# A change to a kernel

A Trainium2 kernel in raw Bass. Each change is traced through the code before it is run; then its result is given, and at the end why.

## The inputs

The reference program's inputs, by name, type and shape:

~~~text
L0_attn_x: float32 [4, 512, 256]
L0_attn_wq: float32 [256, 256]
L0_attn_bq: float32 [256]
L0_attn_wk: float32 [256, 256]
L0_attn_bk: float32 [256]
L0_attn_wv: float32 [256, 256]
L0_attn_bv: float32 [256]
L0_attn_wg: float32 [256, 256]
L0_attn_bg: float32 [256]
L0_attn_wo: float32 [256, 256]
L0_attn_bo: float32 [256]
L0_attn_gn_w: float32 [256]
L0_attn_gn_b: float32 [256]
L0_attn_gamma: float32 [16]
L0_ffn_gate_kernel: float32 [256, 8]
L0_ffn_w0_kernel: float32 [8, 256, 512]
L0_ffn_w1_kernel: float32 [8, 256, 512]
L0_ffn_wo_kernel: float32 [8, 512, 256]
L0_c: float32 [4, 256]
L0_wmod: float32 [256, 1536]
~~~

## The kernel

This version passes the check below. Parts that the changes do not touch are left out, as marked.

~~~python
from contextlib import ExitStack
import concourse.bass as bass
from concourse import mybir
F32 = mybir.dt.float32
F32R = mybir.dt.float32r
I32 = mybir.dt.int32
U32 = mybir.dt.uint32
ALU = mybir.AluOpType
ACT = mybir.ActivationFunctionType
AX = mybir.AxisListType
P = 128
B, S, D = 4, 512, 256
H, DH = 16, 16
FT = D // P
HPT = H // FT
NC = S // P
NTOK = B * S
E, F = 8, 512
KF = F // P
TOPK = 2
EPS = 1e-5
COMB, TOK, BAT, ROW = D, D + E, D + E + 1, D + E + 2
META = ROW - D
REGION = NTOK + P
PAD_ROW = E * REGION
N_TILES = (NTOK * TOPK + E * (P - 1)) // P
EARLY = 9
assert EARLY <= -(-((B - 2) * S * TOPK - E * (P - 1)) // P)
WE = FT * F * 2 + KF * D
FRONT = [("hT0", "act"), ("hT1", "act"), ("q0", "act"), ("q1", "act"), ("k0", "act"), ("k1", "act"),
         ("g0", "act"), ("g1", "act"), ("v01", "dve"), ("kd01", "dve"), ("kd2", "dve"), ("v23", "dve")]
TAIL = [("st0", "dve"), ("h2T0", "act"), ("h2T1", "act"), ("st1", "dve"), ("logits", "dve"), ("st2", "dve"),
        ("rank", "dve"), ("gn", "dve"), ("wo01", "dve"), ("wo23", "dve")]
LATER = ("h2T0", "h2T1", "logits", "rank")
CREDIT = 2
class Ring:
    def __init__(self, items, banks, full, drained, later=()):
        self.names = [n for n, _ in items]
        self.who = [w for _, w in items]
        self.banks, self.full, self.drained, self.later = banks, full, drained, later
    def round(self, b, name):
        return b + 1 if name in self.later else b
    def bank(self, name):
        return self.banks[self.names.index(name) % 2]
    def filled(self, b, name):
        return self.round(b, name) * len(self.names) + (self.names.index(name) + 1)
    def drains(self, b, name):
        return self.count(self.round(b, name), self.names.index(name))
    def count(self, r, i):
        w = self.who[i]
        return self.drained[w], r * self.who.count(w) + (CREDIT + self.who[:i + 1].count(w))
    def free(self, b, name):
        i, r = self.names.index(name), self.round(b, name)
        if i >= 2:
            return self.count(r, i - 2)
        w = self.who[i - 2]
        return self.drained[w], r * self.who.count(w) + (CREDIT - (1 - i))
def adaln_block(nc, x, wq, bq, wk, bk, wv, bv, wg, bg, wo, bo, gn_w, gn_b, gamma,
                gate_k, w0, w1, wo_e, c, wmod, out):
    ctx = ExitStack()
    with ctx:
        offset = {}
        def sb(name, shape, dt=F32):
            offset[name] = nc.sbuf_base
            return ctx.enter_context(nc.sbuf_tensor(name, shape, dt))
        def sem(name):
            return ctx.enter_context(nc.semaphore(name))
        ctx.enter_context(nc.allow_non_contiguous_dma(reason="small vectors"))
        routed = nc.dram_tensor("routed", [PAD_ROW + P, ROW], F32, kind="Internal").ap()
        gb_dram = nc.dram_tensor("gb_dram", [B, D], F32, kind="Internal").ap()
        gsc_dram = nc.dram_tensor("gsc_dram", [B, 3 * D], F32, kind="Internal").ap()
# ... lines 72 to 140 left out
        def half(name, shape, place, of):
            return nc.alloc_sbuf_tensor_at(name, shape, F32R, offset=offset[place] + 4 * of)
# ... lines 143 to 153 left out
        ps = [ctx.enter_context(nc.psum_tensor(f"ps{i}", [P, 512], F32)) for i in range(8)]
# ... lines 155 to 162 left out
        def sems(names):
            return [sem(n) for n in names.split()]
# ... lines 165 to 185 left out
        rt_full, rt_dve, row_used, up0_full, up1_full, th_done, in_done, it_full, it_act, dn_full, y_done = sems(
            "rt_full rt_dve row_used up0_full up1_full th_done in_done it_full it_act dn_full y_done")
        added, added_ok, pool_passed, dve_passed, act_passed = sems("added added_ok pool_passed dve_passed act_passed")
        rt_hi, w_hi_ready, w_lo_ready = sem("rt_hi"), sems("w0_hi_ready w1_hi_ready"), sems("w0_lo_ready w1_lo_ready")
        SMALL, CONSTS = 16 * 10, 12
        N_FRONT_CHAIN, N_TAIL_CHAIN = 4, 42
        def row_loads(i, s):
            if isinstance(i, int):
                return i // 2 + 1
            return loop_loads[0] + s // 2 + 1
        def gbr_value(i, s):
            return gbr_in[s % 2], 16 * row_loads(i, s)
        loop_loads = [None]
        def run_steps(eng, step, first=0):
            loops = (N_TILES - 1 - EARLY) // 4
            for i in range(first, EARLY):
                step(i, i)
            eng.wait_ge(tab_ready, 4)
            with eng.Fori(0, loops) as j:
                loop_loads[0] = 2 * j
                for s in range(EARLY, EARLY + 4):
                    step(4 * j + s, s)
            for i in range(EARLY + 4 * loops, N_TILES + 2):
                step(i, i)
        def expert_up(e, which):
            return we[:, bass.ds(e, 1), which * FT * F:(which + 1) * FT * F].rearrange("p a n -> p (a n)")
        def early(i):
            return isinstance(i, int) and i < EARLY
        def table(i):
            return tabi[0] if early(i) else tabi[1]
        def heads(ap, pairs):
            base = [list(d) for d in ap.ap]
            return bass.AP(ap.tensor, ap.offset, [base[0], [4 * DH, pairs], [3 * DH, 2], [1, DH]])
# ... lines 219 to 225 left out
        def tail_bank(b, name):
            return ps[7] if isinstance(b, int) and b == B - 1 and name in LATER else tail.bank(name)
        def wait(eng, pair):
            eng.wait_ge(pair[0], pair[1])
        def settle(eng, pairs, passed):
            for s, v in pairs:
                eng.wait_ge(s, v)
            eng.sem_inc(passed, 1)
        def tile_of_x(i):
            return xs[:, bass.ds(i, 1), :].rearrange("p a d -> p (a d)")
        def grp(b, n):
            return b * (4 * NC) + n
        block = ctx.enter_context(nc.Block())
        @block.sync
        def _(sp):
            def load_x(b):
                sp.dma_start(xs[:, b * NC:(b + 1) * NC, :], x_v[b]).then_inc(x_in[b], 16)
            def load_expert(e):
                for o, w, k, n in we_v:
                    sp.dma_start(we[:, e, o:o + k * n].rearrange("p (k n) -> p k n", k=k),
                                 w[e].rearrange("(k p) n -> p k n", p=P)).then_inc(we_in, 16)
# ... lines 247 to 267 left out
            def store_x(b, done_sem):
                wait(sp, tail.drains(b, "wo23"))
                sp.dma_start(out_v[bass.ds(b, 1)].rearrange("b p t d -> p (b t) d"),
                             xs[:, bass.ds(b * NC, NC), :]).then_inc(done_sem, 16)
            with sp.Fori(0, B - 1) as b:
                store_x(b, x2_out)
            def load_rows(i, s):
                r = sp.value_load(table(i)[0:1, 0, bass.ds(i, 1)], min_val=0, max_val=PAD_ROW)
                sp.wait_ge(row_used, i + 1)
                sp.dma_start(rows[s % 2], routed[bass.ds(r, P), :]).then_inc(row_in[s % 2], 16)
# ... lines 278 to 302 left out
            sp.wait_ge(gb_out, 16)
            sp.wait_ge(added, 16 * N_TILES)
        @block.gpsimd
        def _(pool):
# ... lines 307 to 330 left out
            g.iota(ecol_i[:, :], [[0, 1]], base=0, channel_multiplier=1).then_inc(const_ready, 1)
            g.iota(tile_i[:, :], [[1, N_TILES]], base=0, channel_multiplier=0).then_inc(const_ready, 1)
            def power(out_, in_, n, done):
                g.tensor_tensor(out_, in_, mhalf[:, 0:n], ALU.pow).then_inc(done, 1)
            def expand_q(b, c):
                if c == 0:
                    wait(pool, front.drains(b, "q0"))
                pool.wait_ge(scored, grp(b, 4 + 4 * (c - 1) + 2))
                q = qT[:, 0, c * P:(c + 1) * P].unsqueeze(1).broadcast_to([P, HPT, P])
                m = hmask[:, :].unsqueeze(2).broadcast_to([P, HPT, P])
                g.tensor_tensor(qx[:, 0, :].rearrange("p (h n) -> p h n", h=HPT), q, m, ALU.mult).then_inc(qx_pool, 1)
            def group_power(b):
                wait(pool, tail.drains(b, "gn"))
                power(grs[:, :], gve[:, :], FT, grstd)
            def modulate(b):
                pool.wait_ge(var2, b + 1)
                power(rs2[:, :], ve2[:, :], NC, rstd2)
                hv = h2[:, :, 0:D]
                pool.wait_ge(h2n_ready, NC * b + NC)
                g.tensor_tensor(hv, hv, gsc[:, bass.ds(b, 1), 2 * D:3 * D].broadcast_to([P, NC, D]),
                                ALU.mult).then_inc(h2m_ready, 1)
                pool.wait_ge(h2m_ready, b + 1)
                g.tensor_tensor(hv, hv, gsc[:, bass.ds(b, 1), D:2 * D].broadcast_to([P, NC, D]),
                                ALU.add).then_inc(h2_ready, 1)
            def scale_wo(b):
                if not (isinstance(b, int) and b == 0):
                    settle(pool, [(tail.full, tail.filled(b - 1, "wo23"))], pool_passed)
                g.tensor_tensor(wob[:, :, :], wo_s[:, :, :], gsc[:, bass.ds(b, 1), 0:D].broadcast_to([P, FT, D]),
                                ALU.mult).then_inc(wob_ready, 1)
            def add_bias(b):
                bog = gsc[:, bass.ds(b, 1), 0:D]
                settle(pool, [(wob_ready, b + 1)], pool_passed)
                g.tensor_tensor(bog, bog, bo_bc[:, :].unsqueeze(1), ALU.mult).then_inc(bog_ready, 1)
                xb = xs[:, bass.ds(NC * b, NC), :]
                settle(pool, [(bog_ready, b + 1)], pool_passed)
                g.tensor_tensor(xb, xb, bog.broadcast_to([P, NC, D]), ALU.add).then_inc(x1_ready, 1)
            def scatter(b, tiles):
                if 0 in tiles:
                    settle(pool, [(idx_ready, b + 1), (row_ready, b + 1)], pool_passed)
                for t in tiles:
                    for k in range(TOPK):
                        g.indirect_dma_start(routed, bass.IndirectOffsetOnAxis(ap=idx[:, k, t:t + 1], axis=0),
                                             h2[:, t, :], None).then_inc(scattered, 16)
            def scatter_done(b):
                pool.wait_ge(scattered, 16 * (TOPK * NC) * b + 16 * (TOPK * NC))
                pool.sem_inc(h2_free, 1)
# ... lines 377 to 404 left out
            def fetch_gb(i, s):
                settle(pool, [(row_used, i + 3), (y_done, i + 1)], pool_passed)
                g.indirect_dma_start(gbr[s % 2], None, gb_dram, bass.IndirectOffsetOnAxis(
                    ap=meta[s % 4][:, BAT - D:BAT - D + 1].bitcast(I32), axis=0)).then_inc(gbr_in[s % 2], 16)
            def weights_lo(i, s):
                e = pool.value_load(table(i)[0:1, 1, bass.ds(i, 1)], min_val=0, max_val=E - 1)
                pool.wait_ge(w_hi_ready[1], i + (1 - EARLY))
                g.tensor_tensor(w_lo[1], expert_up(e, 1), w_hi[1].bitcast(F32), ALU.subtract)\
                    .then_inc(w_lo_ready[1], 1)
            def add_rows(i, s, first=False, last=False):
                if not last:
                    fetch_gb(i + 1, s + 1)
                if not first:
                    pool.wait_ge(added, 16 * i)
                    pool.sem_inc(added_ok, 1)
                settle(pool, [(y_done, i + 3)], pool_passed)
                g.indirect_dma_start(out, bass.IndirectOffsetOnAxis(
                    ap=meta[s % 4][:, TOK - D:TOK - D + 1].bitcast(I32), axis=0), ey[s % 2], None,
                    compute_op=ALU.add).then_inc(added, 16)
                if not (isinstance(i, int) and not EARLY <= i + 3 < N_TILES):
                    weights_lo(i + 3, s + 3)
            group_power(B - 1)
            pool.sem_inc(added_ok, 4)
            pool.wait_ge(gb_out, 16)
            pool.wait_ge(x2_out, 16 * (B - 1))
            fetch_gb(0, 0)
            pool.wait_ge(prod_ready, 2 * B)
            g.memset(tmpl, 0.0).then_inc(tmpl_zero, 1)
            pool.wait_ge(tmpl_zero, 1)
            g.iota(tmpl[:, TOK:TOK + 1].bitcast(I32), [[0, 1]], base=NTOK, channel_multiplier=1).then_inc(tmpl_ready, 1)
            modulate(B - 1)
            for i in range(EARLY):
                add_rows(i, i, first=i == 0)
                if 2 <= i < 2 + NC:
                    scatter(B - 1, (i - 2,))
                if i == EARLY - 4:
                    pool.wait_ge(tab_ready, 4)
            pool.wait_ge(x2_last, 16)
            loops = (N_TILES - 3 - EARLY) // 4
            with pool.Fori(0, loops) as j:
                for s in range(EARLY, EARLY + 4):
# ... lines 446 to 449 left out
        def _(act):
# ... lines 451 to 461 left out
            def normed(b):
                for t in range(NC):
                    i = NC * b + t
                    a.activation(xn[:, t, :], tile_of_x(i), ACT.Identity, scale=rs1[:, bass.ds(i, 1)],
                                 bias=nmr1[:, bass.ds(i, 1)]).then_inc(xn_ready, 1)
            def features(b):
                for ft in range(FT):
                    act.wait_ge(front.full, front.filled(b, f"hT{ft}"))
                    a.activation(hT[:, ft, :], front.bank(f"hT{ft}")[:, :], ACT.Identity,
                                 scale=ca1T[:, ft, bass.ds(b, 1)], bias=saT[:, ft, bass.ds(b, 1)])\
                        .then_inc(front.drained["act"], 1)
            def bias(b, n, dst, vec, tiles=range(FT)):
                for ft in tiles:
                    act.wait_ge(front.full, front.filled(b, f"{n}{ft}"))
                    a.activation(dst[:, ft, :], front.bank(f"{n}{ft}")[:, :], ACT.Identity,
                                 bias=vec[:, ft:ft + 1]).then_inc(front.drained["act"], 1)
            def gate(b):
                for ft in range(FT):
                    act.wait_ge(front.full, front.filled(b, f"g{ft}"))
                    a.activation(z[:, ft, :], front.bank(f"g{ft}")[:, :], ACT.Identity,
                                 bias=bg_s[:, ft:ft + 1]).then_inc(z_ready, 1)
                    a.activation(th[:, ft, :], front.bank(f"g{ft}")[:, :], ACT.Tanh, scale=0.5,
                                 bias=bgh_s[:, ft:ft + 1]).then_inc(front.drained["act"], 1)
            def expand_q(b, c):
                if c == 0:
                    wait(act, front.drains(b, "q1"))
                act.wait_ge(scored, grp(b, 4 + 4 * (c - 1) + 4))
                for h in range(HPT):
                    a.activation(qx[:, 1, h * P:(h + 1) * P], qT[:, 1, c * P:(c + 1) * P], ACT.Copy,
                                 scale=hmask[:, h:h + 1]).then_inc(qx_act, 1)
            def group_normed(b):
                act.wait_ge(gn_ab, b + 1)
                for ft in range(FT):
                    a.activation(ro[:, ft, :], ret[ft][:, :], ACT.Identity, scale=gA[:, ft:ft + 1],
                                 bias=gB[:, ft:ft + 1]).then_inc(ro_ready, 1)
            def h2_features(b):
                for ft in range(FT):
                    act.wait_ge(tail.full, tail.filled(b, f"h2T{ft}"))
                    a.copy(h2T[:, ft, :], tail_bank(b, f"h2T{ft}")[:, :]).then_inc(tail.drained["act"], 1)
            def top_tanh(b):
                act.wait_ge(vd_ready, b + 1)
                a.activation(vt[:, :], vd[:, :], ACT.Tanh, scale=0.5).then_inc(vt_ready, 1)
# ... lines 504 to 540 left out
            def turn_back(i, s):
                act.wait_ge(it_full, i + 3)
                act.wait_ge(dn_full, i + 1)
                a.copy(eit[s % 2], ps[5][:, :].rearrange("p (k n) -> p k n", k=KF)).then_inc(it_act, 1)
            def tanh_part(i, s):
                act.wait_ge(up0_full, i + 1)
                act.wait_ge(in_done, 2 * i + 2)
                a.activation(eth[s % 2], up_ps[s % 2][0][:, :], ACT.Tanh, scale=0.5).then_inc(th_done, 1)
            def weights_hi(i, s, which):
                if isinstance(i, int) and i == EARLY:
                    act.wait_ge(tab_ready, 4)
                    act.wait_ge(we_in, 16 * 3 * E)
                e = act.value_load(table(i)[0:1, 1, bass.ds(i, 1)], min_val=0, max_val=E - 1)
                if not (isinstance(i, int) and i == EARLY):
                    settle(act, [((up0_full, up1_full)[which], i)], act_passed)
                a.copy(w_hi[which], expert_up(e, which)).then_inc(w_hi_ready[which], 1)
            def act_step(i, s):
                if not (isinstance(i, int) and not 0 <= i - 1 < N_TILES):
                    turn_back(i - 1, s - 1)
                if not (isinstance(i, int) and i >= N_TILES):
                    tanh_part(i, s)
                if not (isinstance(i, int) and not EARLY <= i + 1 < N_TILES):
                    for which in range(2):
                        weights_hi(i + 1, s + 1, which)
# ... lines 565 to 573 left out
        def _(dve):
            v = nc.vector
            class Chain:
                def __init__(self, s, per):
                    self.s, self.per, self.k = s, per, 0
                def start(self, b):
                    self.b, self.k = b, 0
                def inc(self, ins):
                    ins.then_inc(self.s, 1)
                    self.k += 1
                def value(self):
                    return self.s, self.b * self.per + self.k
                def wait(self):
                    dve.wait_ge(*self.value())
                def link(self, ins):
                    self.inc(ins)
                    self.wait()
                def end(self):
                    assert self.k == self.per, (self.s, self.k)
# ... lines 593 to 607 left out
            v.tensor_copy(siluT[:, :, :], ps[4][:, 0:FT * B].rearrange("p (k b) -> p k b", k=FT))\
                .then_inc(silu_ready, 1)
            def norm_stats(chain, first, n, tiles, st, mv, ve, ready, between=None):
                for t in range(n):
                    chain.inc(v.bn_stats(st[:, tiles + t, :], tile_of_x(first + t)))
# ... lines 613 to 625 left out
            def shift(tiles, n):
                v.scalar_tensor_tensor(out=nmr1[:, tiles:tiles + n], in0=mv1[:, tiles:tiles + n, 0], scalar=-1.0,
                                       in1=rs1[:, tiles:tiles + n], op0=ALU.mult, op1=ALU.mult).then_inc(shift1, 1)
# ... lines 629 to 670 left out
            def first_stats(b):
                dve.wait_ge(x_in[b], 16)
                norm_stats(ln1, b * NC, NC, b * NC, st1, mv1, ve1, var1)
            def decay_q(b):
                for ft in range(FT):
                    wait(dve, front.drains(b, f"q{ft}"))
                    v.tensor_tensor(qd[:, ft, :].rearrange("p (c n) -> p c n", c=NC),
                                    qT[:, ft, :].rearrange("p (c n) -> p c n", c=NC),
                                    qdec[:, ft, 0:P].unsqueeze(1).broadcast_to([P, NC, P]),
                                    ALU.mult).then_inc(qd_ready, 1)
            def gates(b):
                for ft in range(FT):
                    wait(dve, front.drains(b, f"g{ft}"))
                    zv = z[:, ft, :]
                    fr.inc(v.scalar_tensor_tensor(out=zv, in0=th[:, ft, :], scalar=1.0, in1=zv,
                                                  op0=ALU.add, op1=ALU.mult))
            def rows_v(b, n, t0):
                dve.wait_ge(front.full, front.filled(b, n))
                for t in range(2):
                    ins = v.tensor_tensor(heads(vx[:, t0 + t, :], H // 2),
                                          front.bank(n)[:, t * D:(t + 1) * D].rearrange("p (j q d) -> p j q d", q=2, d=DH),
                                          bv_bc[:, :].rearrange("p (j q d) -> p j q d", q=2, d=DH), ALU.add)
                    if t:
                        ins.then_inc(front.drained["dve"], 1)
                    else:
                        fr.inc(ins)
            def rows_k(b):
                for n, c0, m in (("kd01", 0, 2), ("kd2", 2, 1)):
                    dve.wait_ge(front.full, front.filled(b, n))
                    v.tensor_tensor(kd[:, c0:c0 + m, :].rearrange("p c (h d) -> p c h d", d=DH),
                                    front.bank(n)[:, 0:m * D].rearrange("p (c h d) -> p c h d", c=m, d=DH),
                                    kdec[:, :].unsqueeze(1).unsqueeze(3).broadcast_to([P, m, H, DH]),
                                    ALU.mult).then_inc(front.drained["dve"], 1)
            def chunk_dve(b, c, between={}):
                if c < NC - 1:
                    n = f"st{c}"
                    dve.wait_ge(tail.full, tail.filled(b, n))
                    if c == 2 and isinstance(b, int) and b == 0:
                        dve.sem_inc(tail.drained["dve"], 1)
# ... lines 710 to 721 left out
                for g in range(4):
# ... lines 723 to 725 left out
                    v.tensor_tensor(sm[:, g, :], sc[n % 2][:, :],
                                    dmask[:, 4 * g:4 * g + 4, :].rearrange("p h n -> p (h n)"),
                                    ALU.mult).then_inc(masked, 1)
                    for step in between.get(g, ()):
                        step()
            def group_norm(b, between=None):
                tl.start(b)
                settle(dve, [(pv_done, grp(b, 4 * NC) + 4)], dve_passed)
                for ft in range(FT):
                    tl.inc(v.bn_stats(gst[:, ft, :], ret[ft][:, :]))
                settle(dve, [tl.value()], dve_passed)
                tl.inc(v.bn_aggr(gmv[:, 0, :], gst[:, 0, :]))
                v.bn_aggr(gmv[:, 1, :], gst[:, 1, :]).then_inc(gn_stat, 1)
                dve.wait_ge(gn_full, b + 1)
                gb_ = tail.bank("gn")
                tl.link(v.tensor_copy(gav[:, :, :], gb_[:, 0:2 * FT].rearrange("p (k m) -> p k m", k=FT)))
                tl.link(v.tensor_tensor(gd[:, :], gmv[:, :, 0], gav[:, :, 0], ALU.subtract))
                v.tensor_tensor(gd2[:, :], gd[:, :], gd[:, :], ALU.mult).then_inc(gn_dev, 1)
                dve.wait_ge(tail.full, tail.filled(b, "gn"))
                v.scalar_tensor_tensor(out=gve[:, :], in0=gb_[:, 8:8 + FT], scalar=EPS, in1=gav[:, :, 1],
                                       op0=ALU.add, op1=ALU.add).then_inc(tail.drained["dve"], 1)
                if between is not None:
                    between()
                dve.wait_ge(grstd, b + 1)
                tl.link(v.scalar_tensor_tensor(out=gA[:, :], in0=grs[:, :], scalar=0.5, in1=gnw_s[:, :],
                                               op0=ALU.mult, op1=ALU.mult))
                tl.link(v.tensor_tensor(gt[:, :], gav[:, :, 0], gA[:, :], ALU.mult))
                v.tensor_tensor(gB[:, :], gnb_s[:, :], gt[:, :], ALU.subtract).then_inc(gn_ab, 1)
            def gated(b):
                for ft in range(FT):
                    dve.wait_ge(ro_ready, 2 * b + (2 + ft + 1))
                    v.tensor_tensor(ro[:, ft, :], ro[:, ft, :],
                                    z[:, ft, :],
                                    ALU.mult).then_inc(prod_ready, 1)
            def attention_out(b):
                dve.wait_ge(x1_ready, b + 1)
                for n, t0 in (("wo01", 0), ("wo23", 2)):
                    dve.wait_ge(tail.full, tail.filled(b, n))
                    att = tail.bank(n)[:, :].rearrange("p (t d) -> p t d", t=2)
                    xv = xs[:, bass.ds(NC * b + t0, 2), :]
                    v.tensor_tensor(xv, xv, att, ALU.add).then_inc(tail.drained["dve"], 1)
            def second_stats(b, between=None):
                settle(dve, [tail.drains(b, "wo23")], dve_passed)
                norm_stats(tl, NC * b, NC, 0, st2, mv2, ve2, var2, between)
            def second_norm(b):
                dve.wait_ge(rstd2, b + 1)
                dve.wait_ge(h2_free, b + 1)
                for t in range(NC):
                    v.tensor_scalar(h2[:, t, 0:D], tile_of_x(NC * b + t), mv2[:, t, 0:1], rs2[:, t:t + 1],
                                    ALU.subtract, ALU.mult).then_inc(h2n_ready, 1)
            def take_logits(b):
                dve.wait_ge(tail.full, tail.filled(b, "logits"))
                v.tensor_copy(lg[:, :, :], tail_bank(b, "logits")[:, 0:NC * E].rearrange("p (t e) -> p t e", e=E))\
                    .then_inc(tail.drained["dve"], 1)
            def choose_top(b):
                settle(dve, [tail.drains(b, "logits")], dve_passed)
                for t in range(NC):
                    tl.inc(v.max(mx[:, t, :], lg[:, t, :]))
                tl.wait()
                v.tensor_tensor(vd[:, :], mx[:, :, 0], mx[:, :, 1], ALU.subtract).then_inc(vd_ready, 1)
            def choose_places(b):
                for t in range(NC):
                    tl.inc(v.max_index(ix[:, t, :], mx[:, t, :], lg[:, t, :]))
                tl.wait()
                tl.link(v.tensor_copy(ixf[:, :, :], ix[:, :, 0:TOPK]))
                for k in range(TOPK):
                    tl.inc(v.tensor_tensor(oh[:, k, :, :], erow[:, :].unsqueeze(1).broadcast_to([P, NC, E]),
                                           ixf[:, :, k:k + 1].broadcast_to([P, NC, E]), ALU.is_equal))
                tl.wait()
                v.tensor_tensor(msk[:, :, :], oh[:, 0, :, :], oh[:, 1, :, :], ALU.add).then_inc(msk_ready, 1)
# ... lines 796 to 810 left out
            def places(b):
                dve.wait_ge(tail.full, tail.filled(b, "rank"))
                rk = tail_bank(b, "rank")
                tl.inc(v.tensor_copy(carry_early[:, :], carry[:, 0, :]))
                for t in range(NC):
                    tl.link(v.tensor_tensor(carry[:, t + 1, :], carry[:, t, :],
                                            rk[:, 64 + E * t:64 + E * t + E], ALU.add))
                v.tensor_tensor(pos[:, :, :], rk[:, 0:NC * E].rearrange("p (t e) -> p t e", e=E),
                                carry[:, 0:NC, :], ALU.add).then_inc(tail.drained["dve"], 1)
            def rows_of_tokens(b):
                wait(dve, tail.drains(b, "rank"))
                tl.link(v.tensor_tensor(pos[:, :, :], pos[:, :, :], ebase[:, :].unsqueeze(1).broadcast_to([P, NC, E]), ALU.add))
                for k in range(TOPK):
                    tl.inc(v.tensor_tensor(posk[:, k, :, :], oh[:, k, :, :], pos[:, :, :], ALU.mult))
                tl.wait()
                tl.link(v.tensor_reduce(posf[:, :, :], posk[:, :, :, :], AX.X, ALU.add))
                v.tensor_copy(idx[:, :, :], posf[:, :, :]).then_inc(idx_ready, 1)
                tl.link(v.tensor_copy(carry[:, 0, :], carry[:, NC, :]))
                tl.end()
# ... lines 830 to 872 left out
            def tiles_of_experts(rnd):
                if rnd:
                    tb.link(v.tensor_tensor(padr[:, :], carry[0:1, 0, :], ebase[0:1, :], ALU.add))
                    v.tensor_copy(padi[:, :], padr[:, :]).then_inc(pad_ready, 1)
                else:
                    tb.link(v.memset(done[:, :], 0.0))
                    v.tensor_scalar(base0[:, :], ecol[:, :], float(REGION), float(-PAD_ROW), ALU.mult, ALU.add)\
                        .then_inc(pad_early, 1)
            def tiles_before(rnd):
                dve.wait_ge(table_pe, 3 * rnd + 1)
                tb.link(v.tensor_scalar(cnti[:, :], table_ps[0:E, 0:1], float(P - 1) * rnd, None, ALU.add))
                tb.link(v.tensor_scalar(cnti[:, :], cnti[:, :], 7, None, ALU.logical_shift_right))
                tb.link(v.tensor_copy(tlf[:, :], cnti[:, :]))
                v.tensor_tensor(tls[:, :], tlf[:, :], done[:, :], ALU.subtract).then_inc(tls_ready, 1)
# ... lines 887 to 905 left out
            def table_rows(rnd):
                dve.wait_ge(table_pe, 3 * rnd + 3)
                if rnd:
                    tb.link(v.tensor_copy(tabi[1][:, :, 0:EARLY], tabi[0][:, :, 0:EARLY]))
                lo, hi = (EARLY, N_TILES) if rnd else (0, EARLY)
                v.tensor_scalar(tabi[rnd][:, 0, lo:hi], table_ps[0:1, 128 + lo:128 + hi], float(PAD_ROW), None,
                                ALU.add).then_inc(tab_ready, 1)
                v.tensor_copy(tabi[rnd][:, 1, lo:hi], table_ps[0:1, 128 + N_TILES + lo:128 + N_TILES + hi])\
                    .then_inc(tab_ready, 1)
                dve.wait_ge(tab_ready, 2 * rnd + 2)
            def take_rows(i, s):
                dve.wait_ge(rt_full, i + 1)
                turned = ps[4][:, 0:D].rearrange("p (k n) -> p k n", k=FT)
                if early(i):
                    v.tensor_copy(rT[s % 2], turned).then_inc(rt_dve, 1)
                else:
                    v.tensor_copy(rT_hi[s % 2], turned).then_inc(rt_hi, 1)
                    dve.wait_ge(rt_hi, i + (1 - EARLY))
                    v.tensor_tensor(rT_lo[s % 2], turned, rT_hi[s % 2].bitcast(F32), ALU.subtract).then_inc(rt_dve, 1)
                dve.wait_ge(added_ok, i + 1)
                v.tensor_copy(meta[s % 4][:, :].bitcast(I32), rows[s % 2][:, D:ROW].bitcast(I32)).then_inc(row_used, 1)
            def silu_mul(i, s):
                dve.wait_ge(th_done, i + 1)
                v.scalar_tensor_tensor(out=eth[s % 2], in0=eth[s % 2], scalar=1.0, in1=up_ps[s % 2][0][:, :],
                                       op0=ALU.add, op1=ALU.mult).then_inc(in_done, 1)
            def hidden(i, s):
                dve.wait_ge(up1_full, i + 1)
                dve.wait_ge(in_done, 2 * i + 5)
                dve.wait_ge(it_full, i + 1)
                v.tensor_tensor(ein[s % 2], eth[s % 2], up_ps[s % 2][1][:, :], ALU.mult).then_inc(in_done, 1)
            def weighted(i, s):
                e = dve.value_load(table(i)[0:1, 1, bass.ds(i, 1)], min_val=0, max_val=E - 1)
                dve.wait_ge(dn_full, i + 3)
                wait(dve, gbr_value(i, s))
                dve.wait_ge(added_ok, i + 3)
                v.scalar_tensor_tensor(out=ey[s % 2], in0=down_ps,
                                       scalar=meta[s % 4][:, bass.ds(e, 1)], in1=gbr[s % 2],
                                       op0=ALU.mult, op1=ALU.mult).then_inc(y_done, 1)
            def weights_lo(i, s):
                e = dve.value_load(table(i)[0:1, 1, bass.ds(i, 1)], min_val=0, max_val=E - 1)
                dve.wait_ge(w_hi_ready[0], i + (1 - EARLY))
                v.tensor_tensor(w_lo[0], expert_up(e, 0), w_hi[0].bitcast(F32), ALU.subtract)\
                    .then_inc(w_lo_ready[0], 1)
            def dve_step(i, s):
                const = isinstance(i, int)
                if not (const and not 0 <= i - 1 < N_TILES):
                    hidden(i - 1, s - 1)
                if not (const and not 0 <= i - 2 < N_TILES):
                    weighted(i - 2, s - 2)
                if not (const and not 0 <= i + 1 < N_TILES):
                    take_rows(i + 1, s + 1)
                if not (const and not 0 <= i < N_TILES):
                    silu_mul(i, s)
                if not (const and not EARLY <= i + 1 < N_TILES):
                    weights_lo(i + 1, s + 1)
            b = B - 1
            dve.sem_inc(row_used, 2)
            dve.sem_inc(in_done, 4)
            dve.sem_inc(y_done, 2)
            tiles_of_experts(0)
            chunk_dve(b, 3, {0: [lambda: tiles_before(0)], 2: [lambda: tile_columns(0)]})
            table_rows(0)
            group_norm(b, between=lambda: take_rows(0, 0))
            take_rows(1, 1)
            gated(b)
            silu_mul(0, 0)
            hidden(0, 0)
            attention_out(b)
            wait(dve, tail.drains(b, "wo23"))
            dve.sem_inc(tail.drained["dve"], 2)
            silu_mul(1, 1)
            take_rows(2, 2)
            second_stats(b)
            second_norm(b)
            for i in range(2, 8):
                dve_step(i, i)
                if i == 3:
                    take_logits(b)
                    choose_top(b)
                    choose_places(b)
                    choose_weights(b)
                    dve.sem_inc(tail.drained["dve"], 1)
                elif i == 4:
                    places(b)
                    rows_of_tokens(b)
                    tiles_of_experts(1)
                elif i == 5:
                    tiles_before(1)
                elif i == 6:
                    tile_columns(1)
                elif i == 7:
# ... lines 997 to 999 left out
        def _(pe):
# ... lines 1001 to 1016 left out
            def turn_x(b):
                for ft in range(FT):
                    n = f"hT{ft}"
                    if ft == 0:
                        pe.wait_ge(xn_ready, NC * b + NC)
                    wait(pe, front.free(b, n))
                    for t in range(NC):
                        last = tr(front.bank(n)[:, t * P:(t + 1) * P], xn[:, t, ft * P:(ft + 1) * P], ident[:, :])
                    last.then_inc(front.full, 1)
            def project(b, w, s, tiles=range(FT), between=None):
                for ft in tiles:
                    n = f"{w}{ft}"
                    wait(pe, front.free(b, n))
                    for k in range(FT):
                        if k and between is not None:
                            between()
                        last = mm(front.bank(n)[:, :], s[:, k, ft * P:(ft + 1) * P], hT[:, k, :],
                                  start=k == 0, stop=k == FT - 1)
                    last.then_inc(front.full, 1)
            def rows_k(b):
                wait(pe, front.drains(b, "k1"))
                for n, c0, m in (("kd01", 0, 2), ("kd2", 2, 1)):
                    wait(pe, front.free(b, n))
                    for c in range(m):
                        for ft in range(FT):
                            last = tr(front.bank(n)[:, c * D + ft * P:c * D + (ft + 1) * P],
                                      kT[:, ft, (c0 + c) * P:(c0 + c + 1) * P], ident[:, :])
                    last.then_inc(front.full, 1)
            def rows_v(b, n, t0):
                wait(pe, front.free(b, n))
                for t in range(2):
                    for k in range(FT):
                        last = mm(front.bank(n)[:, t * D:(t + 1) * D], hT[:, k, (t0 + t) * P:(t0 + t + 1) * P],
                                  wv_s[:, k, :], start=k == 0, stop=k == FT - 1)
                last.then_inc(front.full, 1)
            def chunk_pe(b, c, between=None, before_scores={}):
                cs = slice(c * P, (c + 1) * P)
                if c == 0:
                    pe.wait_ge(ro_ready, 2 * b + 2)
                    pe.wait_ge(qd_ready, 2 * b + 2)
                    wait(pe, front.drains(b, "kd2"))
                else:
                    if c == 1:
                        wait(pe, tail.drains(b, "st0"))
                        if isinstance(b, int) and b == 0:
                            pe.sem_inc(tail.full, 2)
                    else:
                        pe.wait_ge(state_up, 4 * b + 2 * (c - 1))
                    if c == 2:
                        wait(pe, front.drains(b, "v23"))
                        if isinstance(b, int) and b == 0:
                            pe.sem_inc(tail.full, 1)
                    for ft in range(FT):
                        mm(ret[ft][:, cs], state[:, ft, :], qd[:, ft, cs], start=True, stop=False,
                           skip_group_check=True)
                if c < NC - 1:
                    n = f"st{c}"
                    wait(pe, tail.free(b, n))
                    for ft in range(FT):
                        last = mm(tail.bank(n)[:, ft * P:(ft + 1) * P], kd[:, c, ft * P:(ft + 1) * P],
                                  heads(vx[:, c, ft * D:(ft + 1) * D], HPT // 2), start=True, stop=True)
                    last.then_inc(tail.full, 1)
                for g in range(4):
                    n, ft = 4 * c + g, g // 2
                    if g == 0:
                        pe.wait_ge(qx_pool, NC * b + (c + 1))
                    elif g == 2:
                        pe.wait_ge(qx_act, NC * HPT * b + HPT * (c + 1))
                    if g in before_scores:
                        before_scores[g]()
                    pe.wait_ge(masked, grp(b, n) + 1)
                    mm(sc[n % 2][:, :], kT[:, ft, cs], qx[:, ft, (g % 2) * 512:(g % 2 + 1) * 512],
                       start=True, stop=True).then_inc(scored, 1)
                if between is not None:
                    between()
                for g in range(4):
                    n, ft = 4 * c + g, g // 2
                    pe.wait_ge(masked, grp(b, n) + (1 + 2))
                    for i in range(4):
                        j, q = (4 * (g % 2) + i) // 2, i % 2
                        at = ft * D + j * 4 * DH + q * 2 * DH
                        last = mm(ret[ft][32 * j:32 * j + 32, cs], vx[:, c, at:at + 2 * DH],
                                  sm[:, g, i * P:(i + 1) * P], start=c == 0 and q == 0, stop=q == 1,
                                  skip_group_check=True)
                    last.then_inc(pv_done, 1)
            def average(b):
                pe.wait_ge(gn_stat, b + 1)
                wait(pe, tail.free(b, "gn"))
                mm(tail.bank("gn")[:, 0:2 * FT], blkavg[:, :], gmv[:, :, :].rearrange("p k m -> p (k m)"),
                   start=True, stop=True).then_inc(gn_full, 1)
            def average_dev(b):
                pe.wait_ge(gn_dev, b + 1)
                mm(tail.bank("gn")[:, 8:8 + FT], blkavg[:, :], gd2[:, :], start=True, stop=True)\
                    .then_inc(tail.full, 1)
            def out_rows(b):
                pe.wait_ge(wob_ready, b + 1)
                pe.wait_ge(prod_ready, 2 * b + 2)
                for n, t0 in (("wo01", 0), ("wo23", 2)):
                    wait(pe, tail.free(b, n))
                    for t in range(2):
                        for k in range(FT):
                            last = mm(tail.bank(n)[:, t * D:(t + 1) * D], ro[:, k, (t0 + t) * P:(t0 + t + 1) * P],
                                      wob[:, k, :], start=k == 0, stop=k == FT - 1)
                    last.then_inc(tail.full, 1)
            def turn_h2(b):
                pe.wait_ge(h2_ready, b + 1)
                for ft in range(FT):
                    n = f"h2T{ft}"
                    wait(pe, tail.free(b, n))
                    if isinstance(b, int) and b == B - 1 and ft:
                        wait(pe, tail.drains(b, "h2T0"))
                    for t in range(NC):
                        last = tr(tail_bank(b, f"h2T{ft}")[:, t * P:(t + 1) * P], h2[:, t, ft * P:(ft + 1) * P], ident[:, :])
                    last.then_inc(tail.full, 1)
            def router(b):
                wait(pe, tail.free(b, "logits"))
                wait(pe, tail.drains(b, "h2T1"))
                for t in range(NC):
                    for k in range(FT):
                        last = mm(tail_bank(b, "logits")[:, t * E:(t + 1) * E], h2T[:, k, t * P:(t + 1) * P],
                                  gate_s[:, k, :], start=k == 0, stop=k == FT - 1)
                last.then_inc(tail.full, 1)
            def rank(b):
                wait(pe, tail.free(b, "rank"))
                pe.wait_ge(msk_ready, b + 1)
                mv = msk[:, :, :].rearrange("p t e -> p (t e)")
                mm(tail_bank(b, "rank")[:, 0:NC * E], tri[:, :], mv, start=True, stop=True)
                mm(tail_bank(b, "rank")[:, 64:64 + NC * E], ones[:, :], mv, start=True, stop=True).then_inc(tail.full, 1)
            turn_x(0)
            for m in range(2):
# ... lines 1147 to 1164 left out
            with pe.Fori(0, B - 1) as b:
# ... lines 1166 to 1180 left out
                chunk_pe(b + 1, 2, between=lambda: rank(b))
            def counts(rnd):
                if rnd:
                    pe.wait_ge(pad_ready, 1)
                else:
                    pe.wait_ge(pad_early, 1)
                rows_so_far = carry[:, 0, :] if rnd else carry_early[:, :]
                mm(table_ps[0:E, 0:1], rows_so_far, ident[:, 0:1], start=True, stop=True).then_inc(table_pe, 1)
            def firsts(rnd):
                pe.wait_ge(tls_ready, 2 * rnd + 1)
                mm(table_ps[0:E, 1:2], tri[0:E, 0:E], tls[:, :], start=True, stop=True).then_inc(table_pe, 1)
            def fold(rnd):
                pe.wait_ge(tls_ready, 2 * rnd + 2)
                mm(table_ps[0:1, 128:128 + 2 * N_TILES], ones[0:E, 0:1], tab[:, :, :].rearrange("e a n -> e (a n)"),
                   start=True, stop=True).then_inc(table_pe, 1)
            def weights(e, o, n):
                return we[:, bass.ds(e, 1), o:o + n].rearrange("p a n -> p (a n)")
            def turn_rows(i, s):
                pe.wait_ge(row_in[s % 2], 16 * row_loads(i, s))
                if not (isinstance(i, int) and i < 1):
                    pe.wait_ge(rt_dve, i)
                for k in range(FT):
                    last = tr(ps[4][:, k * P:(k + 1) * P], rows[s % 2][:, k * P:(k + 1) * P], ident[:, :])
                last.then_inc(rt_full, 1)
            def up_early(i, s, e, which, done):
                for k in range(FT):
                    last = mm(up_ps[s % 2][which][:, :], rT[s % 2][:, k, :],
                              weights(e, (which * FT + k) * F, F), start=k == 0, stop=k == FT - 1)
                last.then_inc(done, 1)
            def up(i, s, which, done):
                dst = up_ps[s % 2][which][:, :]
                pe.wait_ge(w_hi_ready[which], i + (1 - EARLY))
                for k in range(FT):
                    mm(dst, rT_hi[s % 2][:, k, :], w_hi[which][:, k * F:(k + 1) * F], start=k == 0, stop=False)
                    mm(dst, rT_lo[s % 2][:, k, :], w_hi[which][:, k * F:(k + 1) * F], start=False, stop=False)
                pe.wait_ge(w_lo_ready[which], i + (1 - EARLY))
                for k in range(FT):
                    last = mm(dst, rT_hi[s % 2][:, k, :], w_lo[which][:, k * F:(k + 1) * F],
                              start=False, stop=k == FT - 1)
                last.then_inc(done, 1)
            def turn_hidden(i, s):
                pe.wait_ge(in_done, 2 * i + 6)
                pe.wait_ge(it_act, i + 1)
                for k in range(KF):
                    last = tr(ps[5][:, k * P:(k + 1) * P], ein[s % 2][:, k * P:(k + 1) * P], ident[:, :])
                last.then_inc(it_full, 1)
            def down(i, s):
                e = pe.value_load(table(i)[0:1, 1, bass.ds(i, 1)], min_val=0, max_val=E - 1)
                pe.wait_ge(it_act, i + 2)
                pe.wait_ge(y_done, i + 2)
                for k in range(KF):
                    last = mm(down_ps, eit[s % 2][:, k, :], weights(e, 2 * FT * F + k * D, D),
                              start=k == 0, stop=k == KF - 1)
                last.then_inc(dn_full, 1)
            def pe_step(i, s, between=None, before_down=None):
                const = isinstance(i, int)
                here = not (const and i >= N_TILES)
                before = not (const and not 0 <= i - 1 < N_TILES)
                if here:
                    if early(i):
                        e = pe.value_load(table(i)[0:1, 1, bass.ds(i, 1)], min_val=0, max_val=E - 1)
                    pe.wait_ge(rt_dve, i + 1)
                    pe.wait_ge(in_done, 2 * i + 2)
                    up_early(i, s, e, 0, up0_full) if early(i) else up(i, s, 0, up0_full)
                if between is not None:
                    between()
                if before:
                    turn_hidden(i - 1, s - 1)
                if not (const and i + 1 >= N_TILES):
                    turn_rows(i + 1, s + 1)
                if here:
                    up_early(i, s, e, 1, up1_full) if early(i) else up(i, s, 1, up1_full)
                if before_down is not None:
                    before_down()
                if before:
                    down(i - 1, s - 1)
            b = B - 1
            chunk_pe(b, 3, between=lambda: fold(0), before_scores={2: lambda: counts(0), 3: lambda: firsts(0)})
            pe.wait_ge(tab_ready, 2)
            pe.wait_ge(we_in, 16 * 3 * E)
            pe.sem_inc(it_full, 2)
            pe.sem_inc(dn_full, 2)
            average(b)
            average_dev(b)
            turn_rows(0, 0)
            pe_step(0, 0)
            out_rows(b)
            def out_drained():
                wait(pe, tail.drains(b, "wo23"))
                pe.sem_inc(tail.full, 1)
            pe_step(1, 1, before_down=out_drained)
            pe_step(2, 2)
            turn_h2(b)
            def last_router():
                wait(pe, tail.drains(b, "h2T1"))
                pe.sem_inc(tail.full, 1)
                router(b)
            pe_step(3, 3, between=last_router)
            def last_rank():
                wait(pe, tail.drains(b, "logits"))
                pe.sem_inc(tail.full, 1)
                rank(b)
# ... lines 1283 to 1287 left out
_INS = ["attn_x", "attn_wq", "attn_bq", "attn_wk", "attn_bk", "attn_wv", "attn_bv", "attn_wg", "attn_bg", "attn_wo",
        "attn_bo", "attn_gn_w", "attn_gn_b", "attn_gamma", "ffn_gate_kernel", "ffn_w0_kernel", "ffn_w1_kernel",
        "ffn_wo_kernel", "c", "wmod"]
def kernel(**inputs):
# ... lines 1292 to 1297 left out
    for name in _INS:
        a = _np.ascontiguousarray(inputs[f"L0_{name}"])
        arrays[f"in_{name}_dram"] = a
        args.append(nc.dram_tensor(f"in_{name}_dram", a.shape, _mybir.dt.from_np(a.dtype), kind="ExternalInput").ap())
    o = nc.dram_tensor("out_0_dram", [NTOK + P, D], F32, kind="ExternalOutput").ap()
# ... lines 1303 to 1306 left out
~~~

## The check

Each version is built for the chip and then run in the instruction-level simulator with its race detector on. The run must end, and the outputs must be finite and agree with the reference within bounds. A version can fail by a data race, a semaphore race, a deadlock, NaN or inf, wrong values, a read of memory that it has not written, or a refusal by the build. The simulator fills memory that was never written with NaN and refuses most reads of bytes that still belong to an earlier tile. The race detector takes semaphore waits and drains, with what follows from them, as order. Queue order serves between TensorE's matmuls and transposes, except in the row-tile case below; on another engine it does not order a compute instruction's write after an earlier compute instruction's read, whatever the distance. It also counts as data races, when nothing orders them, two engines on one PSUM bank and 32-partition quadrant, reads included; two matmuls from different row tiles of one tiling mode into one bank and quadrant; and two Pool instructions in which different Q7 cores both read or both write the same 16 partitions, the cores being counted from each operand's start partition. A wait on an engine's compute instruction covers its earlier compute instructions. Most reads of SBUF or PSUM bytes last written under another tensor's name are refused, padding included.

## Change 1, to the kernel above

~~~diff
--- before.py
+++ after.py
@@ -423,8 +423,8 @@
                     compute_op=ALU.add).then_inc(added, 16)
                 if not (isinstance(i, int) and not EARLY <= i + 3 < N_TILES):
                     weights_lo(i + 3, s + 3)
+            pool.sem_inc(added_ok, 4)
             group_power(B - 1)
-            pool.sem_inc(added_ok, 4)
             pool.wait_ge(gb_out, 16)
             pool.wait_ge(x2_out, 16 * (B - 1))
             fetch_gb(0, 0)
@@ -741,11 +741,11 @@
                 tl.link(v.tensor_copy(gav[:, :, :], gb_[:, 0:2 * FT].rearrange("p (k m) -> p k m", k=FT)))
                 tl.link(v.tensor_tensor(gd[:, :], gmv[:, :, 0], gav[:, :, 0], ALU.subtract))
                 v.tensor_tensor(gd2[:, :], gd[:, :], gd[:, :], ALU.mult).then_inc(gn_dev, 1)
+                if between is not None:
+                    between()
                 dve.wait_ge(tail.full, tail.filled(b, "gn"))
                 v.scalar_tensor_tensor(out=gve[:, :], in0=gb_[:, 8:8 + FT], scalar=EPS, in1=gav[:, :, 1],
                                        op0=ALU.add, op1=ALU.add).then_inc(tail.drained["dve"], 1)
-                if between is not None:
-                    between()
                 dve.wait_ge(grstd, b + 1)
                 tl.link(v.scalar_tensor_tensor(out=gA[:, :], in0=grs[:, :], scalar=0.5, in1=gnw_s[:, :],
                                                op0=ALU.mult, op1=ALU.mult))
@@ -946,9 +946,9 @@
                 dve.wait_ge(w_hi_ready[0], i + (1 - EARLY))
                 v.tensor_tensor(w_lo[0], expert_up(e, 0), w_hi[0].bitcast(F32), ALU.subtract)\
                     .then_inc(w_lo_ready[0], 1)
-            def dve_step(i, s):
+            def dve_step(i, s, hidden_made=False):
                 const = isinstance(i, int)
-                if not (const and not 0 <= i - 1 < N_TILES):
+                if not hidden_made and not (const and not 0 <= i - 1 < N_TILES):
                     hidden(i - 1, s - 1)
                 if not (const and not 0 <= i - 2 < N_TILES):
                     weighted(i - 2, s - 2)
@@ -976,9 +976,10 @@
             silu_mul(1, 1)
             take_rows(2, 2)
             second_stats(b)
+            hidden(1, 1)
             second_norm(b)
             for i in range(2, 8):
-                dve_step(i, i)
+                dve_step(i, i, hidden_made=i == 2)
                 if i == 3:
                     take_logits(b)
                     choose_top(b)
@@ -1049,7 +1050,7 @@
                         last = mm(front.bank(n)[:, t * D:(t + 1) * D], hT[:, k, (t0 + t) * P:(t0 + t + 1) * P],
                                   wv_s[:, k, :], start=k == 0, stop=k == FT - 1)
                 last.then_inc(front.full, 1)
-            def chunk_pe(b, c, between=None, before_scores={}):
+            def chunk_pe(b, c, between=None, before_scores={}, before_values={}):
                 cs = slice(c * P, (c + 1) * P)
                 if c == 0:
                     pe.wait_ge(ro_ready, 2 * b + 2)
@@ -1091,6 +1092,8 @@
                     between()
                 for g in range(4):
                     n, ft = 4 * c + g, g // 2
+                    if g in before_values:
+                        before_values[g]()
                     pe.wait_ge(masked, grp(b, n) + (1 + 2))
                     for i in range(4):
                         j, q = (4 * (g % 2) + i) // 2, i % 2
@@ -1232,7 +1235,13 @@
                     last = mm(down_ps, eit[s % 2][:, k, :], weights(e, 2 * FT * F + k * D, D),
                               start=k == 0, stop=k == KF - 1)
                 last.then_inc(dn_full, 1)
+            def upward(i, s, e, which, full):
+                if early(i):
+                    up_early(i, s, e, which, full)
+                else:
+                    up(i, s, which, full)
             def pe_step(i, s, between=None, before_down=None):
+                e = None
                 const = isinstance(i, int)
                 here = not (const and i >= N_TILES)
                 before = not (const and not 0 <= i - 1 < N_TILES)
@@ -1241,7 +1250,7 @@
                         e = pe.value_load(table(i)[0:1, 1, bass.ds(i, 1)], min_val=0, max_val=E - 1)
                     pe.wait_ge(rt_dve, i + 1)
                     pe.wait_ge(in_done, 2 * i + 2)
-                    up_early(i, s, e, 0, up0_full) if early(i) else up(i, s, 0, up0_full)
+                    upward(i, s, e, 0, up0_full)
                 if between is not None:
                     between()
                 if before:
@@ -1249,20 +1258,21 @@
                 if not (const and i + 1 >= N_TILES):
                     turn_rows(i + 1, s + 1)
                 if here:
-                    up_early(i, s, e, 1, up1_full) if early(i) else up(i, s, 1, up1_full)
+                    upward(i, s, e, 1, up1_full)
                 if before_down is not None:
                     before_down()
                 if before:
                     down(i - 1, s - 1)
             b = B - 1
-            chunk_pe(b, 3, between=lambda: fold(0), before_scores={2: lambda: counts(0), 3: lambda: firsts(0)})
+            chunk_pe(b, 3, before_scores={2: lambda: counts(0), 3: lambda: firsts(0)},
+                     before_values={2: lambda: fold(0)})
             pe.wait_ge(tab_ready, 2)
             pe.wait_ge(we_in, 16 * 3 * E)
             pe.sem_inc(it_full, 2)
             pe.sem_inc(dn_full, 2)
             average(b)
+            turn_rows(0, 0)
             average_dev(b)
-            turn_rows(0, 0)
             pe_step(0, 0)
             out_rows(b)
             def out_drained():
~~~

### Trace

1. The hunks in order.
- Pool: `pool.sem_inc(added_ok, 4)` moves ahead of `group_power(B - 1)`.
- `group_norm`: `between()` moves ahead of the `tail.full`/"gn" wait and the `gve` instruction.
- `dve_step`: gains a `hidden_made` flag that can skip `hidden(i - 1)`.
- DVE tail: `hidden(1, 1)` is issued between `second_stats(b)` and `second_norm(b)`, and step 2 skips it. It touches ein[1], eth[1], up_ps[1][1] and `in_done`.
- `chunk_pe`: gains `before_values`.
- `upward`: wraps the early/late choice, and `e = None` is preset.
- `fold(0)` moves from before the value matmuls to before value group 2. It touches table_ps and `table_pe`.
- `turn_rows(0, 0)` moves ahead of `average_dev(b)`. It touches ps[4] and `rt_full`.

2. `added_ok`. Its waiters are `take_rows` (i + 1) and `weighted` (i + 3), both on DVE. The increments are the four of credit and later one per `add_rows`, all from the Pool sequencer in program order, so no second source can meet a wait. The credit stands for meta and ey slots that have had no scatter-add yet. Tile 0 writes meta[0] and tile 3 writes meta[3], all first uses. Could the move lose an order? The old place was behind `wait(pool, tail.drains(b, "gn"))`, which is DVE's own increment. The pow after it was never covered, because a sequencer increment does not await it. Pool waits issued earlier still precede the increment. Nothing is lost.

3. Was that move needed? DVE is now at `take_rows(0, 0)` before `gve`. It waits for `added_ok >= 1`, while Pool's `group_power` waits for the drain that `gve` increments. With the credit in its old place these two would form a cycle. With the credit first, Pool gives 4 and then blocks, DVE passes with 4 >= 1, `gve` drains "gn", Pool makes `grstd`, and DVE continues.

4. PE against DVE around "gn", with b = 3.
- DVE: bn_aggr increments `gn_stat`, then DVE waits for `gn_full` 4.
- PE: `average` increments `gn_full`, then `turn_rows(0, 0)` waits only for `row_in[0] >= 16`, and `last.then_inc(rt_full, 1)` follows.
- DVE: gav, gd and gd2, with `gn_dev` incremented before `between()`. `take_rows(0, 0)` then waits for `rt_full >= 1`.
- PE: `average_dev` waits for `gn_dev >= 4`, already issued.
Neither side's wait needs something queued behind the other's.

5. Can `row_in[0]` arrive early enough? `load_rows(0)` waits for `row_used >= 1`, met by `dve.sem_inc(row_used, 2)` at the start of the DVE tail. The table comes from `table_rows(0)`, before `group_norm`. Could SP need a Pool action that sits behind `group_power(B - 1)`? The printed Pool code after it has waits, `fetch_gb(0, 0)`, tmpl, `modulate(B - 1)`, `add_rows` and `scatter(B - 1, ...)`. `fetch_gb(0, 0)` itself waits for `row_used >= 3`, that is, for `take_rows(0)`. The scatters of batch B-2 are not there, so they come earlier. SP's lines 278 to 302 are left out. In the printed old order row 0 was also needed before DVE's wait for `grstd`, so what would newly close a cycle is SP depending on `average_dev`, the "gn" drain or what follows it, and nothing printed shows that.

6. PSUM banks. Does `turn_rows(0, 0)` into ps[4][:, 0:256] damage the averages, which sit in columns 0:4 and 8:10 of `tail.bank("gn")`? The old order put `turn_rows(0, 0)` after `average_dev` with no wait on DVE's `gve` read. If the banks were the same, that would be a PE write against a DVE read of one bank and quadrant, which the check calls a race, and the old version passes. The banks therefore differ, and the `first_mm` clear, which the Trainium skill's PSUM page confines to the written bank, cannot reach across. `average_dev` writes the gn bank after `gn_dev`; the linked gav copy is complete by then, and `take_rows` reads ps[4] only.

7. rT[0] and meta[0] are written earlier. The lost wait is `tail.full` "gn". `rt_full >= 1` covers every earlier PE instruction, values and `average` included; only `average_dev` falls outside, and it reads blkavg and gd2 and writes PSUM. The slot layout is left out, but blkavg cannot lie under rT, since the old order would have destroyed no less only after its last use; that remark does not prove it, and the layout stays unread. `tl` counts are unchanged because `take_rows` has no `tl.inc`. The `gve` inputs are settled by the gav link and the PE wait. Whether batches 0 to 2 pass a `between` is left out.

8. `fold(0)`. Masks for chunk 3 are n = 12 to 15. DVE order is mask 12, `tiles_before(0)`, masks 13 and 14, `tile_columns(0)`, mask 15. PE order is scores 12 and 13, counts, score 14, firsts, score 15, values 0 and 1, fold, values 2 and 3.
- Score 15 waits for masks through 13; firsts waits for `tls_ready` 1, given after mask 12.
- Value 0 waits for mask 12 and value 1 for mask 13.
- fold waits for `tls_ready` 2, which hangs on `table_pe` 2 from firsts, already issued.
- `table_rows(0)` waits for `table_pe >= 3`; only then does DVE reach `pv_done`.
There is no cycle, and `table_pe` is still incremented counts, firsts, fold.

9. fold amid the values. Its one-row output starts with start=True, clearing bits in the table's bank. The ret banks are filled to all 512 columns by the four `cs` slices, so the table is not there. Value group 2 accumulates on ret[1], whose bits stand from `state @ qd`. `sc` is not the table's bank either: mask 15 could run beside fold in the old order too. fold contracts 8 rows and `average` 128, but PE waits for `tab_ready` 2 between them, which orders them through DVE's read.

10. `hidden(1, 1)` waits for `up1_full >= 2`, `in_done >= 7` and `it_full >= 2`.
- `in_done`: credit 4, silu 0 gives 5, hidden 0 gives 6, silu 1 gives 7. Met.
- `it_full`: PE's credit of 2. Met.
- `up1_full`: PE's step 1 runs up0(1), `turn_hidden(0)` (`in_done >= 6`), `turn_rows(2)`, then up1(1). DVE has already passed `take_rows(2, 2)`, so `turn_rows(2)` is done and up1(1) waits for nothing further.
After it `in_done` is 8, and silu 2 gives 9 = 2*2+5 for hidden(2). Order and total match the old code, since `hidden_made=i == 2` skips exactly one call.

11. What gets freed earlier? `turn_hidden(1)` waits for `in_done >= 8` and also `it_act >= 2`, so ps[5] stays protected. `tanh_part(3)` writes eth[1] after `in_done >= 8`, that is, after hidden(1) has read it. up1(3) reuses up_ps[1][1] after `turn_hidden(2)` with `in_done >= 10`. `down(1)` still waits for `y_done >= 3`, from `weighted(0)`. ein[1] now precedes the `rstd2` and `h2_free` waits; those cover Pool's pow and the older scatters, and the overlay of ein is left out.

12. Pool around that move: `modulate(B - 1)` needs `var2` from `second_stats`, still earlier, and `h2n_ready` from `second_norm`, which follows hidden(1). hidden(1) needs nothing from Pool beyond what `attention_out` already had. No cycle.

13. `upward` calls the same two functions with the same arguments. For i >= EARLY, e is None and unused. The steady loop is unchanged: at i = 20, `up` ignores e; at i = N_TILES, `here` is false.

14. Weighing. No printed line gives a fault. The riskiest new access is DVE's read of ps[4] and write of rT[0] before the gn deviation is averaged, closed by `dve.wait_ge(rt_full, i + 1)`, with the Pool cycle avoided by the earlier `added_ok` credit. What remains is the unread layout, SP's left-out lines and other callers' `between`. The forecast is a pass.

Verdict before the run: it passes the check (chance of passing: 86 in 100).

### Result

The version passed the check.

## Why change 1 passed

A near version deadlocked:

~~~text
DeadlockException: Deadlock detected!
simulate(): machine quiescent with 18 timeline(s) still parked — deadlock:
  core 0 I-1508: parked on SemWait { wait: SyncWait { sync_type: semaphore, id: 156, ant_name: Some("gn_ab"), wait_mode: sem_ge_imm, wait_value: Some(4), wait_reg: None }, receive_overhead_ns: 8 }
  core 0 I-2541: parked on SemWait { wait: SyncWait { sync_type: semaphore, id: 195, ant_name: Some("added_ok"), wait_mode: sem_ge_imm, wait_value: Some(1), wait_reg: None }, receive_overhead_ns: 7 }
[cut]
~~~

From that version to this one:

~~~diff
--- before.py
+++ after.py
@@ -424,6 +424,6 @@
                 if not (isinstance(i, int) and not EARLY <= i + 3 < N_TILES):
                     weights_lo(i + 3, s + 3)
+            pool.sem_inc(added_ok, 4)
             group_power(B - 1)
-            pool.sem_inc(added_ok, 4)
             pool.wait_ge(gb_out, 16)
             pool.wait_ge(x2_out, 16 * (B - 1))
~~~

The change puts `between()`, here `take_rows(0, 0)`, ahead of the `gve` instruction on DVE. `take_rows` contains `dve.wait_ge(added_ok, i + 1)`, so DVE needs `added_ok` at 1 before it can issue the instruction that increments the "gn" drain. Pool's `group_power(B - 1)` begins with `wait(pool, tail.drains(b, "gn"))`.

The line that keeps this sound is `pool.sem_inc(added_ok, 4)`, now ahead of `group_power(B - 1)`. Pool grants 4, DVE passes with 4 against 1, `gve` drains "gn", and the power gives `grstd`.

The near version differs only in leaving that credit after `group_power`. Its message shows `added_ok` parked at wait value 1, which matches `take_rows(0, 0)`, and `gn_ab` at 4, which matches `group_normed(B - 1)` on ACT, a victim of the stopped `group_norm`. Pool's own wait is not in the printed part; that it is the "gn" drain follows from the code.

In the kernel before the change `gve` came before `between()`, so the late credit was harmless. The deciding rule is from the code: an engine issues nothing behind an unmet wait, so two engines must not each hold the other's increment behind its wait.

The trace in hindsight. The forecast was right. Step 3 decided it: it named the cycle that the old place of the credit would form, and the near version's run showed `added_ok` parked at 1. Recounted, one detail is off: step 2 counts one increment of `added_ok` per `add_rows`, but the call for tile 0 has `first=True` and gives none; its conclusion stands. The counts of step 10 hold: `in_done` 7 before `hidden(1, 1)`, 8 after it, and 9 for `hidden(2)`.

Step 5 rested on SP's left-out lines, step 7 on the unread layout and on other callers of `group_norm`, and step 11 on the unread overlay of ein. The pass settles these doubts for the simulator's check: row 0 arrives without the "gn" drain, and no earlier write met a race. Nothing was run on a chip.

To carry over. When work containing a semaphore wait is moved ahead of an engine's drain increment, check that the engine supplying the awaited credit does not issue it behind a wait on that same drain.
